# A change to a kernel

A Trainium2 kernel in raw Bass. Each change is traced through the code before it is run; then its result is given, and at the end why.

## The inputs

From the reference program:

~~~python
kernel_name = 'mk_decoder_preln_d1_seqx_r4_d7d0c3'
~~~

The reference program's inputs, by name, type and shape:

~~~text
x: float32 [16, 256, 256]
ctx_1024: float32 [16, 256, 256]
L0_attn_Wq: float32 [256, 256]
L0_attn_Wk: float32 [256, 256]
L0_attn_Wv: float32 [256, 256]
L0_attn_Wo: float32 [256, 256]
L0_attn_omega: float32 [128, 64]
L0_attn_W1: float32 [256, 1024]
L0_attn_b1: float32 [1024]
L0_attn_W2: float32 [1024, 256]
L0_attn_b2: float32 [256]
L0_attn_gamma: float32 [256]
L0_attn_beta: float32 [256]
L0_xattn_edge_index: int32 [2, 16]
L0_xattn_Wq: float32 [256, 256]
L0_xattn_bq: float32 [256]
L0_xattn_Wk: float32 [256, 256]
L0_xattn_bk: float32 [256]
L0_xattn_Wv: float32 [256, 256]
L0_xattn_bv: float32 [256]
L0_ffn_Wg: float32 [16, 256]
L0_ffn_W1: float32 [16, 256, 176]
L0_ffn_W2: float32 [16, 176, 256]
L0_ffn_W3: float32 [16, 256, 176]
~~~

## The kernel

This version passes the check below. Parts that the changes do not touch are left out, as marked.

~~~python
from contextlib import ExitStack
import concourse.bass as bass
from concourse import mybir
F32 = mybir.dt.float32
F32R = mybir.dt.float32r
I32 = mybir.dt.int32
ALU = mybir.AluOpType
ACT = mybir.ActivationFunctionType
AX_X = mybir.AxisListType.X
P = 128
LN_EPS = 1e-5
ATTN_LN_EPS = 1e6
FEAT_EPS = 1e-6
def decoder(nc, x, ctxT, WqT, WkT, Wv, Wo, omegaT, W1, b1, W2, b2, gamma, beta,
            xWqT, xbq, xWkT, xbk, xWvT, xbv, WgT, E1, E3, E2, out):
    NSEQ, S, D = x.shape
    DC = D // P
    TS = S // P
    NT = NSEQ * TS
# ... lines 20 to 23 left out
    NE = WgT.shape[1]
    INTER = E1.shape[2]
    IR = INTER - P
    TOPK = 2
    SLOT_TILES = NT * TOPK + NE
    NASSIGN = NT * P * TOPK
    SCORE_SCALE = float(D) ** -0.5
    PHI_SCALE = float(M) ** -0.5
    PROJ_SCALE = float(DH) ** -0.25
    V1W = DH + 1
    ATW = S + P
    assert DC == 2 and TS == 2 and H * P == 512 and M == P and FC == 8
    xn3_dram = nc.dram_tensor("xn3_rows", (NT * P, D), F32, kind="Internal").ap()
    y_dram = nc.dram_tensor("expert_rows", (NASSIGN + SLOT_TILES * P, D), F32, kind="Internal").ap()
# ... lines 38 to 43 stand in the diff
        def sb(name, shape, dt=F32):
            return stack.enter_context(nc.sbuf_tensor(name, shape, dt))
        def sem(name):
            return stack.enter_context(nc.semaphore(name))
        X = sb("X", [P, NT, D])
        wg_sb = sb("wg_sb", [P, DC, NE])
# ... lines 50 to 56 left out
        ident = sb("ident", [P, P])
        mask = sb("mask", [P, ATW])
        before = sb("before", [P, P])
        ones = sb("ones", [P, P])
        halfneg = sb("halfneg", [P, TS])
# ... lines 62 to 73 stand in the diff
        rstd = sb("rstd", [P, 4, TS])
        nmax = sb("nmax", [P, 4, H])
        den = sb("den", [P, TS, H])
        rden = sb("rden", [P, TS, H])
# ... lines 78 to 93 stand in the diff
            return scope.enter_context(nc.sbuf_tensor(name, shape, dt))
        def pair(name, n):
            return tuple(sb1(f"{name}_{part}", [P, n], F32R)[:, :] for part in ("hi", "lo"))
        def cut(tiles, pattern, **sizes):
            return tuple(t.rearrange(pattern, **sizes) for t in tiles)
# ... lines 99 to 117 left out
        xnT, hT, attnT = (cut(pair(n, DC * S), "p (c s) -> p c s", c=DC) for n in ("xnT", "hT", "attnT"))
        xn_next, xn, attn, y, xn2, pr, xn3, xn3T, ctx_raw = (sb1(n, [P, TS, D])[:, :, :] for n in (
# ... lines 120 to 125 stand in the diff
        e2a_sb = sb("e2a_sb", [P, NE, D])[:, :, :]
        e2b_sb = sb("e2b_sb", [P, NE, D])[:, :, :]
        fill = freed_cols - DC * NE * 2 * INTER - 2 * NE * D
        assert fill > 0
        sb("fill", [P, fill])
        narrow = sb("narrow", [P, 17 * 512])
        place = [0]
# ... lines 133 to 144 stand in the diff
        xg = carve(GB * D).rearrange("p (u d) -> p u d", u=GB)
        yg = carve(GB * D).rearrange("p (u d) -> p u d", u=GB)
        xgT = carve(2 * D).rearrange("p (u c s) -> p u c s", u=2, c=DC)
        silu = carve(2 * INTER).rearrange("p (u i) -> p u i", u=2)
        hid = carve(2 * INTER).rearrange("p (u i) -> p u i", u=2)
        hidT = carve(2 * 2 * P).rearrange("p (u c s) -> p u c s", u=2, c=2)
        gidx = sb("gidx", [P, GB], I32)
        sidx = sb("sidx", [P, GB], I32)
        place[0] = 0
        YB = 4
        yl = carve(YB * TS * TOPK * D).rearrange("p (u t j d) -> p u t j d", u=YB, t=TS, j=TOPK)
        ps = stack.enter_context(nc.psum_tensor("ps", [P, 8, 512], F32))
# ... lines 157 to 159 left out
        x_loaded, ctx_loaded, xn3_stored = sem("x_loaded"), sem("ctx_loaded"), sem("xn3_stored")
        blank, const_ready = sem("blank"), sem("const_ready")
# ... lines 162 to 174 left out
        v_ps, v1_ready = sem("v_ps"), sem("v1_ready")
# ... lines 176 to 185 left out
        score_ps, snmax_ready, pr_ready, rsum_ready = sem("score_ps"), sem("snmax_ready"), sem("pr_ready"), sem("rsum_ready")
        v2_ps, v2_ready, prT_ps, prT_ready = sem("v2_ps"), sem("v2_ready"), sem("prT_ps"), sem("prT_ready")
# ... lines 188 to 196 stand in the diff
        xgT_ps, xgT_ready, e13_ps, silu_ready, hid_ready, hidT_ps, hidT_ready, e2_ps, yg_ready = (sem(n) for n in (
            "xgT_ps", "xgT_ready", "e13_ps", "silu_ready", "hid_ready", "hidT_ps", "hidT_ready", "e2_ps", "yg_ready"))
# ... lines 199 to 217 stand in the diff
            with eng.Fori(1, SLOT_TILES // GB - 1) as g:
                for u in range(GB):
                    step(g * GB + u, u, False)
            for u in range(GB):
                step(SLOT_TILES - GB + u, u, True)
        def first(n):
            return isinstance(n, int) and n == 0
        def tiles_of(seq):
            return bass.ds(seq * TS, TS)
        block = stack.enter_context(nc.Block())
        @block.sync
        def _(sp):
            def load(dst, src, s):
                sp.dma_start(dst, src).then_inc(s, 16)
            def load_x(n):
                if not first(n):
                    sp.wait_ge(x_loaded, n * 16)
                sp.dma_start(X[:, tiles_of(n), :], x_v[:, tiles_of(n), :]).then_inc(x_loaded, 16)
# ... lines 236 to 251 left out
            load(bq_sb[:, :], xbq, cross_loaded)
            load(bk_sb[:, :], xbk, cross_loaded)
# ... lines 254 to 259 stand in the diff
                    for n, w in enumerate((E1, E3)):
                        load(e13_sb[:, c, :, n * INTER:(n + 1) * INTER],
# ... lines 262 to 268 stand in the diff
                    if not (isinstance(b, int) and b == NSEQ - 1):
                        sp.wait_ge(ctx_ready, b + 1)
                        sp.dma_start(ctx_raw, ctx_v[:, bass.ds(b + 1, 1), :, :]
                                     .rearrange("p b c s -> p (b c) s")).then_inc(ctx_loaded, 16)
                    sp.wait_ge(xn3_ready, b + 1)
                    sp.dma_start(xn3_v[:, tiles_of(b), :], xn3).then_inc(xn3_stored, 16)
                if isinstance(i, int) and i == NSEQ:
                    load_experts()
            in_turns(sp, turn)
            for u in range(GB):
                sp.wait_ge(scattered[u], 16 * (SLOT_TILES // GB))
            sp.wait_ge(yg_ready, SLOT_TILES)
            def fetch(n, u):
                if not (isinstance(n, int) and n < YB):
                    sp.wait_ge(sum_ready, n - YB + 1)
# ... lines 284 to 291 left out
        def _(pool):
            pool.memset(ones[:, :], 1.0).then_inc(blank, 1)
            pool.memset(halfneg[:, :], -0.5).then_inc(const_ready, 1)
            pool.memset(eps_ln[:, :], LN_EPS).then_inc(const_ready, 1)
            pool.memset(eps_attn[:, :], ATTN_LN_EPS).then_inc(const_ready, 1)
            pool.memset(feat_eps[:, :], FEAT_EPS).then_inc(const_ready, 1)
            pool.memset(v1[:, :, :, DH:V1W], 1.0).then_inc(const_ready, 1)
            pool.memset(mask[:, :], 1.0).then_inc(blank, 1)
            pool.wait_ge(blank, 2)
            pool.affine_select(out=ident[:, :], in_=ones[:, :], compare_op=ALU.is_equal, fill=0.0, base=0,
                               pattern=[[-1, P]], channel_multiplier=1).then_inc(const_ready, 1)
            pool.affine_select(out=before[:, :], in_=ones[:, :], compare_op=ALU.is_gt, fill=0.0, base=0,
                               pattern=[[1, P]], channel_multiplier=-1).then_inc(const_ready, 1)
            for lo in (0, S):
# ... lines 306 to 320 stand in the diff
            def root(n, seq, eps):
                pool.wait_ge(mv_ready[n], seq + 1)
                pool.tensor_tensor(veps[:, n, :], mv[:, n, :, 1], eps[:, :], ALU.add).then_inc(veps_ready[n], 1)
                pool.wait_ge(veps_ready[n], seq + 1)
                pool.tensor_tensor(rstd[:, n, :], veps[:, n, :], halfneg[:, :], ALU.pow).then_inc(rstd_ready[n], 1)
            def add_bias(seq, row, after, done):
                hold(pool, after, seq + 1)
                xs = X[:, tiles_of(seq), :]
                pool.tensor_tensor(xs, xs, row[:, :].unsqueeze(1).broadcast_to([P, TS, D]), ALU.add).then_inc(done, 1)
            def split_ctx(seq):
                hold(pool, ctx_loaded, (seq + 1) * 16)
# ... lines 332 to 338 stand in the diff
                        hold(pool, y_ready, a)
                    pool.tensor_copy(xn, xn_next).then_inc(xn_kept, 1)
                    add_bias(a, b2_sb, xn_ready, xb2_ready)
                if isinstance(i, int) and i == 1:
                    pool.wait_ge(split_lo, N_SPLIT)
                    split_ctx(0)
                if b is not None:
                    add_bias(b, bv_sb, xn2_ready, xbv_ready)
# ... lines 347 to 352 stand in the diff
                    root(3, b, eps_ln)
                if f is not None:
                    root(2, f, eps_ln)
                if a is not None:
# ... lines 357 to 362 stand in the diff
                if not (isinstance(s, int) and s < GB):
                    hold(pool, xgT_ps, s - GB + 1)
                pool.tensor_copy(gidx[:, u:u + 1], gath_i[:, bass.ds(s, 1)]).then_inc(gidx_ready, 1)
                hold(pool, gidx_ready, s + 1)
                pool.indirect_dma_start(xg[:, u, :], None, xn3_dram, bass.IndirectOffsetOnAxis(gidx[:, u:u + 1], 0))\
                    .then_inc(gathered[u], 16)
            def scatter(s, u):
                if not (isinstance(s, int) and s < GB):
                    hold(pool, scattered[u], (s - u) * PER)
                pool.tensor_copy(sidx[:, u:u + 1], scat_i[:, bass.ds(s, 1)]).then_inc(sidx_ready, 1)
# ... lines 373 to 386 left out
            for u in range(GB):
                pool.wait_ge(scattered[u], 16 * (SLOT_TILES // GB))
        @block.tensor
        def _(pe):
            def mm(out_, lhsT, rhs, start=True, stop=True):
                return pe.matmul(out_, lhsT, rhs, start=start, stop=stop)
# ... lines 393 to 417 left out
            pe.wait_ge(const_ready, N_CONST)
            for n in range(2):
                for c in range(DC):
                    for h in range(H):
                        lo = n * H * D + h * D + c * P
                        last = mm(ps[:, 2 * n + c, h * M:(h + 1) * M], raw_wT[:, lo:lo + P], raw_wT[:, 2 * H * D:])
                    last.then_inc(fused_ps, 1)
# ... lines 425 to 431 stand in the diff
                def project(g, w):
                    t = g % TS
# ... lines 434 to 446 left out
                if b is not None:
                    pe.wait_ge(ctx_ready, b + 1)
                    by_feature(7, ctx, xwk).then_inc(k_ps, 1)
                    if not first(b):
                        pe.wait_ge(logit_ready, b)
# ... lines 452 to 464 left out
                if b is not None:
                    pe.wait_ge(kT_ready, b + 1)
                    pe.wait_ge(qT_ready, b + 1)
                    for t in range(TS):
# ... lines 469 to 472 left out
                if f is not None:
# ... lines 474 to 479 stand in the diff
                    ffn_in(2, 0)
# ... lines 481 to 512 left out
                if a is not None:
                    pe.wait_ge(qpT_ready, a + 1)
                    pe.wait_ge(kpT_ready, a + 1)
                    for h in range(H):
                        mm(ps[:, h, 0:S], kpT[:, h, 0:P], qpT[:, h, :])
                        mm(ps[:, h, S:ATW], kpT[:, h, P:S], qpT[:, h, P:S]).then_inc(aT_ps, 1)
                if f is not None:
                    ffn_out(1, 0, FC // 2)
                if a is not None:
                    pe.wait_ge(v1_ready, a + 1)
                    for h in range(H):
# ... lines 524 to 526 left out
                        mm(ps[:, 1, col], aT[:, h, P:S], v1[:, 0, h, :], True, False)
                        last = mm(ps[:, 1, col], aT[:, h, S:ATW], v1[:, 1, h, :], False, True)
# ... lines 529 to 534 left out
                if a is not None:
# ... lines 536 to 541 stand in the diff
                    for t in range(TS):
                        for c in range(DC):
                            last = mm(ps[:, 6, t * NE:(t + 1) * NE], xn3T[:, c, t * P:(t + 1) * P], wg_sb[:, c, :],
# ... lines 545 to 549 left out
                if first(i):
                    pe.wait_ge(ffn_loaded, 16 * 6)
                    for ff in range(FC):
                        for c in range(DC):
                            last = mm(ps[:, 4, ff:ff + 1], raw_w1[:, c, ff * P:(ff + 1) * P], bet_sb[:, c:c + 1],
                                      c == 0, c == DC - 1)
# ... lines 556 to 575 stand in the diff
            def expert_of(s):
                return pe.value_load(expert_i[0:1, bass.ds(s, 1)], min_val=0, max_val=NE - 1)
            def turn_rows(s, u):
                pe.wait_ge(gathered[u], (s - u) * PER + 16)
                for c in range(DC):
                    last = pe.transpose(ps[:, u % 2, c * P:(c + 1) * P], xg[:, u, c * P:(c + 1) * P], ident[:, :])
# ... lines 582 to 589 left out
            def turn_hidden(s, u):
                pe.wait_ge(hid_ready, s + 1)
                pe.transpose(ps[:, 4 + u % 2, 0:P], hid[:, u % 2, 0:P], ident[:, :])
                pe.transpose(ps[0:IR, 4 + u % 2, P:2 * P], hid[:, u % 2, P:INTER], ident[:, :]).then_inc(hidT_ps, 1)
# ... lines 594 to 616 left out
        def _(act):
            def copy(out_, in_):
                return act.activation(out_, in_, ACT.Copy)
            def bank(n):
                return ps[:, n, :].rearrange("p (a b) -> p a b", a=2)
            act.wait_ge(const_ready, N_CONST)
            for n, w in enumerate((wq, wk)):
# ... lines 624 to 626 left out
            def copy_next(a):
                act.wait_ge(xnT_ps, a + 1)
                copy(xnT[0], bank(5)).then_inc(xnT_hi, 1)
            act.wait_ge(attn_loaded, 16 * 2)
# ... lines 631 to 637 stand in the diff
                        .then_inc(v1_ready, 1)
# ... lines 639 to 660 left out
                if b is not None:
                    act.wait_ge(xn2T_ps, b + 1)
                    copy(xn2T[0], bank(6)).then_inc(xn2T_hi, 1)
                if a is not None:
                    features(0)
                if f is not None:
                    act.wait_ge(zT_ps, f + 1)
                    copy(hT[0], bank(4)).then_inc(hT_hi, 1)
# ... lines 669 to 674 left out
                    features(1)
# ... lines 676 to 681 stand in the diff
                    for t in range(TS):
# ... lines 683 to 686 left out
                    hidden(1, 3)
# ... lines 688 to 693 stand in the diff
                if a is not None:
                    features(2)
                    features(3)
                if b is not None:
                    act.wait_ge(prT_ps, b + 1)
                    copy(prT[0], bank(7)).then_inc(prT_hi, 1)
# ... lines 700 to 705 left out
                if b is not None:
                    act.wait_ge(xn3T_ps, b + 1)
                    copy(xn3T, bank(7)).then_inc(xn3T_ready, 1)
                if a is not None:
                    act.wait_ge(attnT_ps, a + 1)
                    copy(attnT[0], bank(2)).then_inc(attnT_hi, 1)
                if nxt is not None:
                    copy_next(nxt)
                if first(i):
# ... lines 715 to 718 left out
                    for c in range(2):
                        half = slice(c * FC // 2, (c + 1) * FC // 2)
                        copy(w2[0][:, half, :], raw_w2[:, half, :]).then_inc(split_hi, 1)
                    act.wait_ge(cross_loaded, 16 * 7)
                    act.mul(xwq[0], raw_xq[:, :, :], SCORE_SCALE).then_inc(split_hi, 1)
                    copy(xwk[0], raw_xk[:, :, :]).then_inc(split_hi, 1)
# ... lines 725 to 731 stand in the diff
                if not (isinstance(s, int) and s < 2):
# ... lines 733 to 735 left out
            def rows_out(s, u):
# ... lines 737 to 739 left out
                copy(yg[:, u, :], ps[:, 6 + u % 2, 0:D]).then_inc(yg_ready, 1)
# ... lines 741 to 748 left out
            with act.Fori(0, NSEQ) as n:
                act.wait_ge(sum_ready, n + 1)
                act.dma_start(out_v[:, tiles_of(n), :], X[:, tiles_of(n), :]).then_inc(out_stored, 16)
            act.wait_ge(out_stored, 16 * NSEQ)
        @block.vector
        def _(dve):
# ... lines 755 to 773 left out
            def rest(dst, whole, hi, waits, value, done):
                dve.wait_ge(waits, value)
                dve.tensor_tensor(dst, whole, hi.bitcast(F32), ALU.subtract).then_inc(done, 1)
            def rest_biased(dst, whole, bias, hi, waits, value, done):
# ... lines 778 to 782 left out
            dve.wait_ge(const_ready, N_CONST)
# ... lines 784 to 786 left out
            for n, w in enumerate((wq, wk)):
                for c in range(DC):
                    dve.wait_ge(split_hi, 2 * n + c + 1)
                    dve.scalar_tensor_tensor(w[1][:, c, :], ps[:, 2 * n + c, :], PROJ_SCALE,
                                             w[0][:, c, :].bitcast(F32), ALU.mult, ALU.subtract).then_inc(split_lo, 1)
            for n, (w, raw) in enumerate(((wv, raw_v), (wo, raw_o))):
                rest(w[1], raw[:, :, :], w[0], split_hi, 5 + n, split_lo)
# ... lines 794 to 800 stand in the diff
                                      negate=True).then_inc(nmax_ready, 1)
                def hidden(g):
                    rest(fT[1][:, 2 * g:2 * g + 2, :], relu[:, g % 2], fT[0][:, 2 * g:2 * g + 2, :],
# ... lines 804 to 814 left out
                if f is not None:
# ... lines 816 to 826 stand in the diff
                if f is not None:
# ... lines 828 to 853 left out
                if a is not None:
                    for h in range(H):
                        dve.wait_ge(aT_ps, a * 4 + (h + 1))
                        dve.tensor_tensor(aT[:, h, :], ps[:, h, 0:ATW], mask[:, :], ALU.mult).then_inc(aT_ready, 1)
# ... lines 858 to 860 left out
                if nxt is not None:
                    dve.wait_ge(xn_kept, nxt)
                    ln_apply(0, nxt, lambda t: x_tile(nxt, t), xn_next, xn_ready)
                if b is not None:
                    if not first(b):
                        dve.wait_ge(xn3_stored, b * 16)
                    ln_apply(3, b, lambda t: x_tile(b, t), xn3, xn3_ready)
                if a is not None:
                    num = ps[:, 0:TS, 0:H * V1W].rearrange("p t (h d) -> p t h d", h=H)
                    dve.wait_ge(num_ps, a + 1)
                    dve.tensor_scalar(den[:, :, :], num[:, :, :, DH], FEAT_EPS, None, ALU.add).then_inc(den_ready, 1)
# ... lines 872 to 878 left out
                if nxt is not None:
                    rest_next(nxt)
                if f is not None:
                    dve.wait_ge(w2_ps, f + 1)
                    dve.wait_ge(xb2_ready, f + 1)
                    xs = X[:, tiles_of(f), :]
                    dve.tensor_tensor(xs, bank(4), xs, ALU.add).then_inc(x1_ready, 1)
                    hold(dve, x1_ready, f + 1)
# ... lines 887 to 893 stand in the diff
                    dve.wait_ge(xn_kept, a + 1)
                    dve.tensor_tensor(y, bank(3), xn, ALU.add).then_inc(y_ready, 1)
                    hold(dve, y_ready, a + 1)
# ... lines 897 to 899 left out
                if first(i):
# ... lines 901 to 909 left out
                    dve.scalar_tensor_tensor(xwq[1], raw_xq[:, :, :], SCORE_SCALE, xwq[0].bitcast(F32),
                                             ALU.mult, ALU.subtract).then_inc(split_lo, 1)
                    rest(xwk[1], raw_xk[:, :, :], xwk[0], split_hi, 12, split_lo)
                    rest(xwv[1], raw_xv[:, :, :], xwv[0], split_hi, 13, split_lo)
                    dve.tensor_scalar(bq_sb[:, :], bq_sb[:, :], SCORE_SCALE, None, ALU.mult).then_inc(split_lo, 1)
                    dve.wait_ge(b1_ps, 1)
                    dve.tensor_tensor(b1_sb[:, :], ps[:, 4, 0:FC], b1_sb[:, :], ALU.add).then_inc(b1_ready, 1)
            in_turns(dve, turn)
            steps = [0]
            def then(ins):
# ... lines 920 to 998 stand in the diff
            then(dve.tensor_tensor(scat_f[:, :], table[:, :], gath_f[:, :], ALU.add))
            then(dve.tensor_scalar(scat_i[:, :], scat_f[:, :], -1.0, None, ALU.add))
            then(dve.tensor_scalar(gath_j[:, :], table[:, :], -1.0, 0.0, ALU.add, ALU.max))
            dve.tensor_scalar(gath_i[:, :], gath_j[:, :], 1, None, ALU.logical_shift_right).then_inc(plan_ready, 1)
            dve.wait_ge(plan_ready, 1)
# ... lines 1004 to 1081 left out
~~~

## The check

Each version is built for the chip and then run in the instruction-level simulator with its race detector on. The run must end, and the outputs must be finite and agree with the reference within bounds. A version can fail by a data race, a semaphore race, a deadlock, NaN or inf, wrong values, a read of memory that it has not written, or a refusal by the build. The simulator fills memory that was never written with NaN and refuses most reads of bytes that still belong to an earlier tile. The race detector takes semaphore waits and drains, with what follows from them, as order. Queue order serves between TensorE's matmuls and transposes, except in the row-tile case below; on another engine it does not order a compute instruction's write after an earlier compute instruction's read, whatever the distance. It also counts as data races, when nothing orders them, two engines on one PSUM bank and 32-partition quadrant, reads included; two matmuls from different row tiles of one tiling mode into one bank and quadrant; and two Pool instructions in which different Q7 cores both read or both write the same 16 partitions, the cores being counted from each operand's start partition. A wait on an engine's compute instruction covers its earlier compute instructions. Most reads of SBUF or PSUM bytes last written under another tensor's name are refused, padding included.

## Change 1, to the kernel above

~~~diff
--- before.py
+++ after.py
@@ -38,6 +38,9 @@
     x_v = x.rearrange("b (t p) d -> p (b t) d", p=P)
     out_v = out.rearrange("b (t p) d -> p (b t) d", p=P)
     ctx_v = ctxT.rearrange("b (c p) s -> p b c s", p=P)
+    TABLE_ROWS = NE * NT + 1
+    table_dram = nc.dram_tensor("assignments", (TABLE_ROWS, P), F32, kind="Internal").ap()
+    table_flat = table_dram.rearrange("r (c o) -> (r c) o", o=1)
     xn3_v = xn3_dram.rearrange("(t p) d -> p t d", p=P)
     y_v = y_dram[0:NASSIGN, :].rearrange("(t p j) d -> p t (j d)", p=P, j=TOPK)
     with ExitStack() as stack:
@@ -62,12 +65,19 @@
         eps_ln = sb("eps_ln", [P, TS])
         eps_attn = sb("eps_attn", [P, TS])
         feat_eps = sb("feat_eps", [P, 1])
-        iota_slot = sb("iota_slot", [P, P])
-        iota_tile = sb("iota_tile", [P, SLOT_TILES])
-        iota_back = sb("iota_back", [P, NE])
+        back = sb("back", [P, TS, NE])
+        part_no = sb("part_no", [P, 1])
+        place0 = sb("place0", [P, NE])
         assign_no = sb("assign_no", [P, NT, TOPK])
         dump_no = sb("dump_no", [P, SLOT_TILES])
-        logits = sb("logits", [P, NT, NE])
+        logits, eq, masked, oh, upto = (sb(n, [P, TS, NE]) for n in ("logits", "eq", "masked", "oh", "upto"))
+        hot = sb("hot", [P, TOPK, TS, NE])
+        best, pick = sb("best", [P, TOPK, TS]), sb("pick", [P, TOPK, TS])
+        counts = sb("counts", [P, 2 * TS, NE])
+        carry = sb("carry", [P, TS, NE])
+        sums = sb("sums", [P, TOPK, TS, NE])
+        place_i = sb("place_i", [P, TOPK * TS], I32)
+        assign = sb("assign", [P, TS * TOPK])
         stat = sb("stat", [P, 4, TS, 6])
         mv = sb("mv", [P, 4, TS, 2])
         veps = sb("veps", [P, 4, TS])
@@ -78,16 +88,16 @@
         snmax = sb("snmax", [P, TS])
         ssum = sb("ssum", [P, TS])
         rsum = sb("rsum", [P, TS])
-        best1, best2, pick1, pick2, gap, egap, gden, gate1, gate2 = (sb(n, [P, NT]) for n in (
-            "best1", "best2", "pick1", "pick2", "gap", "egap", "gden", "gate1", "gate2"))
+        gap, egap, gden, gate1, gate2 = (sb(n, [P, NT]) for n in ("gap", "egap", "gden", "gate1", "gate2"))
         need_i, need_s = sb("need_i", [P, NE], I32), sb("need_s", [P, NE], I32)
-        need, cum_a, cum_b, base = (sb(n, [P, NE]) for n in ("need", "cum_a", "cum_b", "base"))
-        slot = sb("slot", [P, NT, TOPK])
-        slot_i, slot_hi_i, slot_lo_i = (sb(n, [P, NT, TOPK], I32) for n in ("slot_i", "slot_hi_i", "slot_lo_i"))
-        slot_hi, slot_lo = sb("slot_hi", [P, NT, TOPK]), sb("slot_lo", [P, NT, TOPK])
+        total, need, cum_a, cum_b, ended, ended_need = (sb(n, [P, NE]) for n in (
+            "total", "need", "cum_a", "cum_b", "ended", "ended_need"))
+        expert_of_tile, first_tile, row_f, row_g = (sb(n, [P, 1]) for n in (
+            "expert_of_tile", "first_tile", "row_f", "row_g"))
+        row_i = sb("row_i", [P, 1], I32)
+        by_tile = sb("by_tile", [P, P])
         table, empty, scat_f, gath_f = (sb(n, [P, SLOT_TILES]) for n in ("table", "empty", "scat_f", "gath_f"))
         scat_i, gath_i, gath_j = (sb(n, [P, SLOT_TILES], I32) for n in ("scat_i", "gath_i", "gath_j"))
-        expert_f = sb("expert_f", [P, SLOT_TILES])
         expert_i = sb("expert_i", [1, SLOT_TILES], I32)
         early_scope = ExitStack()
         def sb1(name, shape, dt=F32, scope=early_scope):
@@ -120,6 +130,7 @@
             "xn_next", "xn", "attn", "y", "xn2", "pr", "xn3", "xn3T", "ctx_raw"))
         relu = sb1("relu", [P, 2, 2, S])
         v1 = sb1("v1", [P, TS, H, V1W])
+        zero_rows = relu[:, :, :, :].rearrange("p a b s -> p (a b s)")[:, 0:TABLE_ROWS]
         aT = phi[:, :, :, :].rearrange("p g h m -> p (g h m)")[:, 0:H * ATW].rearrange("p (h s) -> p h s", h=H)
         early_scope.close()
         e13_sb = sb("e13_sb", [P, DC, NE, 2 * INTER])
@@ -133,12 +144,6 @@
         def carve(n):
             place[0] += n
             return narrow[:, place[0] - n:place[0]]
-        oh1, oh2, oh, masked, tmp_a, tmp_b, tot = (carve(NT * NE).rearrange("p (t e) -> p t e", e=NE) for _ in range(7))
-        HB = 4
-        hot_slot = carve(HB * P).rearrange("p (u s) -> p u s", u=HB)
-        hot_tile = carve(HB * SLOT_TILES).rearrange("p (u s) -> p u s", u=HB)
-        early = carve(SLOT_TILES * NE).rearrange("p (s e) -> p s e", e=NE)
-        place[0] = 0
         GB = 8
         PER = 16 // GB
         LAG = 2
@@ -188,9 +193,14 @@
         av_ps, xbv_ready, x2_ready = sem("av_ps"), sem("xbv_ready"), sem("x2_ready")
         xn3T_ps, xn3T_ready = sem("xn3T_ps"), sem("xn3T_ready")
         logit_ps, logit_ready = sem("logit_ps"), sem("logit_ready")
+        chosen = sem("chosen")
+        ranked = sem("ranked")
         routed = sem("routed")
-        gap_ready, egap_ready, oh_ready, rank_ps, hot_ready, table_ps, plan_ready = (sem(n) for n in (
-            "gap_ready", "egap_ready", "oh_ready", "rank_ps", "hot_ready", "table_ps", "plan_ready"))
+        (table_zero, table_cleared, oh_ready, rank_ps, counts_ready, hot_used, assign_ready, place_ready, placed,
+         gap_ready, egap_ready, row_ready, expert_ps, table_loaded, table_ps, plan_ready) = (sem(n) for n in (
+             "table_zero", "table_cleared", "oh_ready", "rank_ps", "counts_ready", "hot_used", "assign_ready",
+             "place_ready", "placed", "gap_ready", "egap_ready", "row_ready", "expert_ps", "table_loaded",
+             "table_ps", "plan_ready"))
         gidx_ready, sidx_ready = sem("gidx_ready"), sem("sidx_ready")
         gathered = [sem(f"gathered{u}") for u in range(GB)]
         scattered = [sem(f"scattered{u}") for u in range(GB)]
@@ -199,19 +209,20 @@
         y_loaded = [sem(f"y_loaded{u}") for u in range(YB)]
         part_ready, sum_ready, out_stored = sem("part_ready"), sem("sum_ready"), sem("out_stored")
         held = sem("held")
-        N_CONST = 14
+        N_CONST = 15
         N_SPLIT = 14
         def hold(eng, s, value):
             eng.wait_ge(s, value)
             eng.sem_inc(held)
         def in_turns(eng, turn):
             for i in range(3):
-                turn(i, i, i - 1 if i >= 1 else None, i - 2 if i >= 2 else None, i + 1)
+                turn(i, i, i - 1 if i >= 1 else None, i - 2 if i >= 2 else None, None, i + 1)
             with eng.Fori(3, NSEQ - 1) as i:
-                turn(i, i, i - 1, i - 2, i + 1)
-            turn(NSEQ - 1, NSEQ - 1, NSEQ - 2, NSEQ - 3, None)
-            turn(NSEQ, None, NSEQ - 1, NSEQ - 2, None)
-            turn(NSEQ + 1, None, None, NSEQ - 1, None)
+                turn(i, i, i - 1, i - 2, i - 3, i + 1)
+            turn(NSEQ - 1, NSEQ - 1, NSEQ - 2, NSEQ - 3, NSEQ - 4, None)
+            turn(NSEQ, None, NSEQ - 1, NSEQ - 2, NSEQ - 3, None)
+            turn(NSEQ + 1, None, None, NSEQ - 1, NSEQ - 2, None)
+            turn(NSEQ + 2, None, None, None, NSEQ - 1, None)
         def in_groups(step, eng):
             for u in range(GB):
                 step(u, u, False)
@@ -254,6 +265,9 @@
             load(bv_sb[:, :], xbv.partition_broadcast(P), cross_loaded)
             load(wg_sb[:, :, :], WgT.rearrange("(c p) n -> p c n", p=P), cross_loaded)
             load(ctx_raw, ctx_v[:, 0, :, :], ctx_loaded)
+            sp.wait_ge(table_zero, 1)
+            sp.dma_start(table_dram.rearrange("r c -> (r c)").rearrange("(p k) -> p k", p=P), zero_rows)\
+                .then_inc(table_cleared, 16)
             def load_experts():
                 sp.wait_ge(w2_ps, NSEQ)
                 for c in range(DC):
@@ -262,7 +276,7 @@
                              w[:, c * P:(c + 1) * P, :].rearrange("e p i -> p e i"), em_loaded)
                 load(e2a_sb, E2[:, 0:P, :].rearrange("e p d -> p e d"), e2_loaded)
                 load(e2b_sb[0:IR], E2[:, P:INTER, :].rearrange("e p d -> p e d"), e2_loaded)
-            def turn(i, a, f, b, nxt):
+            def turn(i, a, f, b, r, nxt):
                 if nxt is not None:
                     load_x(nxt)
                 if b is not None:
@@ -306,15 +320,16 @@
                 pool.affine_select(out=mask[:, lo:lo + P], in_=mask[:, lo:lo + P], compare_op=ALU.is_ge, fill=0.0,
                                    base=0, pattern=[[1, P]], channel_multiplier=-1).then_inc(const_ready, 1)
             fl = {"allow_small_or_imprecise_dtypes": True}
-            pool.iota(iota_slot[:, :], pattern=[[1, P]], base=0, channel_multiplier=0, **fl).then_inc(const_ready, 1)
-            pool.iota(iota_tile[:, :], pattern=[[1, SLOT_TILES]], base=0, channel_multiplier=0, **fl)\
+            pool.iota(back[:, :, :], pattern=[[0, TS], [-1, NE]], base=NE, channel_multiplier=0, **fl)\
                 .then_inc(const_ready, 1)
-            pool.iota(iota_back[:, :], pattern=[[-1, NE]], base=NE, channel_multiplier=0, **fl)\
-                .then_inc(const_ready, 1)
+            pool.iota(part_no[:, :], pattern=[[1, 1]], base=0, channel_multiplier=1, **fl).then_inc(const_ready, 1)
+            for c in (place0[:, :], carry[:, 0, :]):
+                pool.iota(c, pattern=[[NT * P, NE]], base=0, channel_multiplier=0, **fl).then_inc(const_ready, 1)
             pool.iota(assign_no[:, :, :], pattern=[[P * TOPK, NT], [1, TOPK]], base=1, channel_multiplier=TOPK, **fl)\
                 .then_inc(const_ready, 1)
             pool.iota(dump_no[:, :], pattern=[[P, SLOT_TILES]], base=NASSIGN + 1, channel_multiplier=1, **fl)\
                 .then_inc(const_ready, 1)
+            pool.memset(zero_rows, 0.0).then_inc(table_zero, 1)
             pool.wait_ge(const_ready, N_CONST)
             pool.wait_ge(ffn_loaded, 16 * 6)
             pool.wait_ge(cross_loaded, 16 * 7)
@@ -332,7 +347,40 @@
                 pool.tensor_copy(ctx[0], ctx_raw).then_inc(ctx_hi, 1)
                 hold(pool, ctx_hi, seq + 1)
                 pool.tensor_tensor(ctx[1], ctx_raw, ctx[0].bitcast(F32), ALU.subtract).then_inc(ctx_ready, 1)
-            def turn(i, a, f, b, nxt):
+            RANK_STEPS = 3 + 4
+            def place_assignments(r):
+                step = [0]
+                def then(ins):
+                    step[0] += 1
+                    ins.then_inc(ranked, 1)
+                    pool.wait_ge(ranked, r * RANK_STEPS + step[0])
+                if first(r):
+                    pool.wait_ge(table_cleared, 16)
+                else:
+                    hold(pool, placed, r * 16 * TOPK * TS)
+                pool.tensor_copy(assign[:, :], assign_no[:, tiles_of(r), :].rearrange("p t j -> p (t j)"))\
+                    .then_inc(assign_ready, 1)
+                pool.wait_ge(counts_ready, r + 1)
+                then(pool.tensor_tensor(carry[:, 1, :], carry[:, 0, :], counts[:, TS, :], ALU.add))
+                then(pool.tensor_tensor(upto[:, :, :], carry[:, :, :], counts[:, 0:TS, :], ALU.add))
+                then(pool.tensor_tensor(carry[:, 0, :], carry[:, 1, :], counts[:, TS + 1, :], ALU.add))
+                for j in range(TOPK):
+                    last = pool.tensor_tensor(sums[:, j, :, :], hot[:, j, :, :], upto[:, :, :], ALU.mult)
+                last.then_inc(hot_used, 1)
+                pool.wait_ge(hot_used, r + 1)
+                n = NE
+                while n > 1:
+                    n //= 2
+                    then(pool.tensor_tensor(sums[:, :, :, 0:n], sums[:, :, :, 0:n], sums[:, :, :, n:2 * n], ALU.add))
+                pool.tensor_copy(place_i[:, :], sums[:, :, :, 0].rearrange("p j t -> p (j t)")).then_inc(place_ready, 1)
+                hold(pool, place_ready, r + 1)
+                hold(pool, assign_ready, r + 1)
+                for j in range(TOPK):
+                    for t in range(TS):
+                        k, n = j * TS + t, t * TOPK + j
+                        pool.indirect_dma_start(table_flat, bass.IndirectOffsetOnAxis(place_i[:, k:k + 1], 0),
+                                                assign[:, n:n + 1], None).then_inc(placed, 16)
+            def turn(i, a, f, b, r, nxt):
                 if a is not None:
                     hold(pool, xn_ready, a + 1)
                     if not first(a):
@@ -347,6 +395,8 @@
                     if not (isinstance(b, int) and b == NSEQ - 1):
                         hold(pool, v2_ps, b + 1)
                         split_ctx(b + 1)
+                if r is not None:
+                    place_assignments(r)
                 if nxt is not None:
                     root(0, nxt, eps_ln)
                 if b is not None:
@@ -357,6 +407,10 @@
                     root(1, a, eps_attn)
             root(0, 0, eps_ln)
             in_turns(pool, turn)
+            pool.wait_ge(placed, NSEQ * 16 * TOPK * TS)
+            pool.wait_ge(row_ready, 1)
+            pool.indirect_dma_start(by_tile[:, :], None, table_dram, bass.IndirectOffsetOnAxis(row_i[:, :], 0))\
+                .then_inc(table_loaded, 16)
             pool.wait_ge(plan_ready, 1)
             pool.wait_ge(xn3_stored, 16 * NSEQ)
             def gather(s, u):
@@ -425,7 +479,7 @@
             def turn_next(a):
                 pe.wait_ge(xn_ready, a + 1)
                 turn_tiles(5, xn_next).then_inc(xnT_ps, 1)
-            def turn(i, a, f, b, nxt):
+            def turn(i, a, f, b, r, nxt):
                 if first(i):
                     turn_next(0)
                     pe.wait_ge(split_lo, 6)
@@ -474,6 +528,13 @@
                     ffn_in(1, 3)
                 if b is not None:
                     by_token(6, ctx, xwv).then_inc(v2_ps, 1)
+                if r is not None:
+                    if a is not None:
+                        pe.wait_ge(v1_ready, a + 1)
+                    pe.wait_ge(oh_ready, r + 1)
+                    oh_rows = oh[:, :, :].rearrange("p t e -> p (t e)")
+                    mm(ps[:, 5, 0:TS * NE], before[:, :], oh_rows)
+                    mm(ps[:, 5, TS * NE:2 * TS * NE], ones[:, :], oh_rows).then_inc(rank_ps, 1)
                 if f is not None:
                     if a is not None:
                         pe.wait_ge(phi_ready, a * 4 + 2)
@@ -536,6 +597,8 @@
                     pe.wait_ge(attn_ready, a + 1)
                     turn_tiles(2, attn).then_inc(attnT_ps, 1)
                 if nxt is not None:
+                    if r is not None:
+                        pe.wait_ge(counts_ready, r + 1)
                     turn_next(nxt)
                 if b is not None:
                     pe.wait_ge(xn3T_ready, b + 1)
@@ -556,20 +619,10 @@
                     last.then_inc(b1_ps, 1)
                     pe.wait_ge(split_lo, N_SPLIT)
             in_turns(pe, turn)
-            pe.wait_ge(oh_ready, 1)
-            oh_all = oh.rearrange("p t e -> p (t e)")
-            mm(ps[:, 0, :], before[:, :], oh_all)
-            mm(ps[:, 1, :], ones[:, :], oh_all).then_inc(rank_ps, 1)
-            def place_assignments(g, begin, end):
-                for k in range(HB):
-                    pe.wait_ge(hot_ready, g * HB + (k + 1))
-                    pe.matmul(ps[:, 2, 0:SLOT_TILES], hot_slot[:, k, :], hot_tile[:, k, :], start=begin and k == 0,
-                              stop=end and k == HB - 1).then_inc(table_ps, 1)
-            HG = NT * TOPK // HB
-            place_assignments(0, True, False)
-            with pe.Fori(1, HG - 1) as g:
-                place_assignments(g, False, False)
-            place_assignments(HG - 1, False, True)
+            pe.wait_ge(row_ready, 1)
+            mm(ps[0:1, 1, 0:P], expert_of_tile[:, :], ident[:, :]).then_inc(expert_ps, 1)
+            pe.wait_ge(table_loaded, 16)
+            pe.transpose(ps[:, 2, 0:P], by_tile[:, :], ident[:, :]).then_inc(table_ps, 1)
             pe.wait_ge(em_loaded, 16 * 4)
             pe.wait_ge(e2_loaded, 16 * 2)
             pe.wait_ge(plan_ready, 1)
@@ -631,7 +684,7 @@
             for w, raw in ((wv, raw_v), (wo, raw_o)):
                 copy(w[0], raw[:, :, :]).then_inc(split_hi, 1)
             copy_next(0)
-            def turn(i, a, f, b, nxt):
+            def turn(i, a, f, b, r, nxt):
                 if a is not None:
                     act.wait_ge(v_ps, a + 1)
                     copy(v1[:, :, :, 0:DH], ps[:, 5, :].rearrange("p (t h d) -> p t h d", t=TS, h=H))\
@@ -676,6 +729,7 @@
                 if f is not None:
                     if first(f):
                         act.wait_ge(b1_ready, 1)
+                        act.wait_ge(table_cleared, 16)
                     hidden(0, 2)
                 if b is not None:
                     act.wait_ge(snmax_ready, b + 1)
@@ -688,6 +742,12 @@
                 if b is not None:
                     act.wait_ge(v2_ps, b + 1)
                     copy(v2[0], bank(6)).then_inc(v2_hi, 1)
+                if r is not None:
+                    if not first(r):
+                        act.wait_ge(hot_used, r)
+                    act.wait_ge(rank_ps, r + 1)
+                    copy(counts[:, :, :].rearrange("p n e -> p (n e)"), ps[:, 5, 0:2 * TS * NE])\
+                        .then_inc(counts_ready, 1)
                 if f is not None:
                     hidden(2, 0)
                     hidden(3, 1)
@@ -725,7 +785,7 @@
                     copy(xwv[0], raw_xv[:, :, :]).then_inc(split_hi, 1)
                     act.wait_ge(split_lo, N_SPLIT)
             in_turns(act, turn)
-            act.wait_ge(gap_ready, 1)
+            act.wait_ge(gap_ready, NSEQ)
             act.activation(egap[:, :], gap[:, :], ACT.Exp).then_inc(egap_ready, 1)
             act.wait_ge(plan_ready, 1)
             def gate_half(s, u):
@@ -794,7 +854,25 @@
             def rest_next(a):
                 rest(xnT[1], bank(5), xnT[0], xnT_hi, a + 1, xnT_ready)
             rest_next(0)
-            def turn(i, a, f, b, nxt):
+            CHOICE_STEPS = 4 + 1 + 4
+            def choose(r, j, scores):
+                step = [j * 5]
+                def then(ins):
+                    step[0] += 1
+                    ins.then_inc(chosen, 1)
+                    dve.wait_ge(chosen, r * CHOICE_STEPS + step[0])
+                then(dve.tensor_reduce(best[:, j, :], scores[:, :, :], AX_X, ALU.max))
+                for t in range(TS):
+                    last = dve.scalar_tensor_tensor(eq[:, t, :], scores[:, t, :], best[:, j, t:t + 1], back[:, t, :],
+                                                    ALU.is_equal, ALU.mult)
+                then(last)
+                then(dve.tensor_reduce(pick[:, j, :], eq[:, :, :], AX_X, ALU.max))
+                then(dve.tensor_tensor(hot[:, j], back[:, :, :], pick[:, j, :].unsqueeze(2).broadcast_to([P, TS, NE]),
+                                       ALU.is_equal))
+                if j == 0:
+                    then(dve.scalar_tensor_tensor(masked[:, :, :], hot[:, 0], -3e38, scores[:, :, :],
+                                                  ALU.mult, ALU.add))
+            def turn(i, a, f, b, r, nxt):
                 def row_max(g):
                     dve.wait_ge(proj_ps, a * 4 + (g + 1))
                     dve.tensor_reduce(nmax[:, g, :], ps[:, g, :].rearrange("p (h m) -> p h m", h=H), AX_X, ALU.max,
@@ -816,11 +894,21 @@
                     rest(hT[1], bank(4), hT[0], hT_hi, f + 1, hT_ready)
                 if b is not None:
                     rest_biased(qT[1], bank(6), bq_sb, qT[0], qT_hi, b + 1, qT_ready)
+                if r is not None:
+                    if not first(r):
+                        dve.wait_ge(hot_used, r)
+                    choose(r, 0, logits)
                 if b is not None:
                     dve.wait_ge(score_ps, b + 1)
                     dve.tensor_reduce(snmax[:, :], bank(7), AX_X, ALU.max, negate=True).then_inc(snmax_ready, 1)
                 if f is not None:
                     hidden(0)
+                if r is not None:
+                    choose(r, 1, masked)
+                    dve.tensor_tensor(oh[:, :, :], hot[:, 0], hot[:, 1], ALU.add).then_inc(oh_ready, 1)
+                    dve.tensor_tensor(gap[:, tiles_of(r)], best[:, 1, :], best[:, 0, :], ALU.subtract)\
+                        .then_inc(gap_ready, 1)
+                if f is not None:
                     hidden(1)
                 if b is not None:
                     rest(v2[1], bank(6), v2[0], v2_hi, b + 1, v2_ready)
@@ -887,7 +975,7 @@
                     ln_stats(2, f, lambda t: x_tile(f, t))
                 if b is not None:
                     hold(dve, logit_ps, b + 1)
-                    dve.tensor_copy(logits[:, tiles_of(b), :],
+                    dve.tensor_copy(logits[:, :, :],
                                     ps[:, 6, 0:TS * NE].rearrange("p (t e) -> p t e", e=NE)).then_inc(logit_ready, 1)
                 if a is not None:
                     dve.wait_ge(wo_ps, a + 1)
@@ -920,79 +1008,33 @@
                 steps[0] += 1
                 ins.then_inc(routed, 1)
                 dve.wait_ge(routed, steps[0])
-            def over_e(row):
-                return row.unsqueeze(2).broadcast_to([P, NT, NE])
-            def over_t(row):
-                return row.unsqueeze(1).broadcast_to([P, NT, NE])
-            dve.wait_ge(logit_ready, NSEQ)
-            dve.wait_ge(xn3_stored, 16 * NSEQ)
-            back = over_t(iota_back[:, :])
-            def choose(scores, best, pick, hot):
-                then(dve.tensor_reduce(best[:, :], scores, AX_X, ALU.max))
-                then(dve.tensor_tensor(tmp_a, scores, over_e(best[:, :]), ALU.is_equal))
-                then(dve.tensor_tensor(tmp_b, tmp_a, back, ALU.mult))
-                then(dve.tensor_reduce(pick[:, :], tmp_b, AX_X, ALU.max))
-                then(dve.tensor_tensor(hot, back, over_e(pick[:, :]), ALU.is_equal))
-            choose(logits[:, :, :], best1, pick1, oh1)
-            then(dve.scalar_tensor_tensor(masked, oh1, -3e38, logits[:, :, :], ALU.mult, ALU.add))
-            choose(masked, best2, pick2, oh2)
-            dve.tensor_tensor(gap[:, :], best2[:, :], best1[:, :], ALU.subtract).then_inc(gap_ready, 1)
-            dve.tensor_tensor(oh, oh1, oh2, ALU.add).then_inc(oh_ready, 1)
             dve.wait_ge(egap_ready, 1)
             then(dve.tensor_scalar(gden[:, :], egap[:, :], 1.0, None, ALU.add))
             then(dve.reciprocal(gate1[:, :], gden[:, :]))
             then(dve.tensor_tensor(gate2[:, :], gate1[:, :], egap[:, :], ALU.mult))
-            dve.wait_ge(rank_ps, 1)
-            per_tile = ps[:, 1, :].rearrange("p (t e) -> p t e", e=NE)
-            then(dve.tensor_copy(tot, per_tile))
-            src, bufs, n = tot, (tmp_a, tmp_b), 1
-            while n < NT:
-                dst = bufs[0]
-                bufs = bufs[::-1]
-                dve.tensor_copy(dst[:, 0:n, :], src[:, 0:n, :])
-                then(dve.tensor_tensor(dst[:, n:, :], src[:, n:, :], src[:, 0:NT - n, :], ALU.add))
-                src, n = dst, 2 * n
-            upto, spare = src, bufs[0]
-            then(dve.tensor_scalar(need_i[:, :], upto[:, NT - 1, :], float(P - 1), None, ALU.add))
+            dve.wait_ge(hot_used, NSEQ)
+            then(dve.tensor_tensor(total[:, :], carry[:, 0, :], place0[:, :], ALU.subtract))
+            then(dve.tensor_scalar(need_i[:, :], total[:, :], float(P - 1), None, ALU.add))
             then(dve.tensor_scalar(need_s[:, :], need_i[:, :], 7, None, ALU.logical_shift_right))
             then(dve.tensor_copy(need[:, :], need_s[:, :]))
-            csrc, cbufs, n = need, (cum_a, cum_b), 1
+            cum, cbufs, n = need, (cum_a, cum_b), 1
             while n < NE:
                 dst = cbufs[0]
                 cbufs = cbufs[::-1]
-                dve.tensor_copy(dst[:, 0:n], csrc[:, 0:n])
-                then(dve.tensor_tensor(dst[:, n:], csrc[:, n:], csrc[:, 0:NE - n], ALU.add))
-                csrc, n = dst, 2 * n
-            cum = csrc
-            then(dve.tensor_tensor(base[:, :], cum[:, :], need[:, :], ALU.subtract))
-            then(dve.tensor_tensor(spare, upto, tot, ALU.subtract))
-            then(dve.scalar_tensor_tensor(masked, over_t(base[:, :]), float(P), spare, ALU.mult, ALU.add))
-            then(dve.tensor_tensor(spare, masked, ps[:, 0, :].rearrange("p (t e) -> p t e", e=NE), ALU.add))
-            for j, hot in enumerate((oh1, oh2)):
-                then(dve.tensor_tensor(masked, hot, spare, ALU.mult))
-                then(dve.tensor_reduce(slot[:, :, j], masked, AX_X, ALU.add))
-            then(dve.tensor_copy(slot_i[:, :, :], slot[:, :, :]))
-            then(dve.tensor_scalar(slot_hi_i[:, :, :], slot_i[:, :, :], 7, None, ALU.logical_shift_right))
-            then(dve.tensor_scalar(slot_lo_i[:, :, :], slot_i[:, :, :], P - 1, None, ALU.bitwise_and))
-            then(dve.tensor_copy(slot_hi[:, :, :], slot_hi_i[:, :, :]))
-            then(dve.tensor_copy(slot_lo[:, :, :], slot_lo_i[:, :, :]))
-            then(dve.tensor_tensor(early[0:1], cum[0:1, :].unsqueeze(1).broadcast_to([1, SLOT_TILES, NE]),
-                                   iota_tile[0:1, :].unsqueeze(2).broadcast_to([1, SLOT_TILES, NE]), ALU.is_le))
-            then(dve.tensor_reduce(expert_f[0:1, :], early[0:1], AX_X, ALU.add))
-            then(dve.tensor_scalar(expert_i[:, :], expert_f[0:1, :], float(NE - 1), None, ALU.min))
-            def hots(g, again):
-                for k in range(HB):
-                    t, j = g * (HB // TOPK) + k // TOPK, k % TOPK
-                    if again:
-                        dve.wait_ge(table_ps, g * HB + (k + 1 - HB))
-                    dve.tensor_scalar(hot_slot[:, k, :], iota_slot[:, :], slot_lo[:, bass.ds(t, 1), j], None,
-                                      ALU.is_equal)
-                    dve.tensor_scalar(hot_tile[:, k, :], iota_tile[:, :], slot_hi[:, bass.ds(t, 1), j],
-                                      assign_no[:, bass.ds(t, 1), j], ALU.is_equal, ALU.mult).then_inc(hot_ready, 1)
-            hots(0, False)
-            with dve.Fori(1, NT * TOPK // HB) as g:
-                hots(g, True)
-            dve.wait_ge(table_ps, NT * TOPK)
+                dve.tensor_copy(dst[:, 0:n], cum[:, 0:n])
+                then(dve.tensor_tensor(dst[:, n:], cum[:, n:], cum[:, 0:NE - n], ALU.add))
+                cum, n = dst, 2 * n
+            then(dve.tensor_scalar(ended[:, :], cum[:, :], part_no[:, :], None, ALU.is_le))
+            dve.tensor_tensor(ended_need[:, :], ended[:, :], need[:, :], ALU.mult)
+            then(dve.tensor_reduce(expert_of_tile[:, :], ended[:, :], AX_X, ALU.add))
+            then(dve.tensor_reduce(first_tile[:, :], ended_need[:, :], AX_X, ALU.add))
+            then(dve.tensor_tensor(row_f[:, :], part_no[:, :], first_tile[:, :], ALU.subtract))
+            then(dve.scalar_tensor_tensor(row_g[:, :], expert_of_tile[:, :], float(NT), row_f[:, :],
+                                          ALU.mult, ALU.add))
+            dve.tensor_scalar(row_i[:, :], row_g[:, :], float(TABLE_ROWS - 1), None, ALU.min).then_inc(row_ready, 1)
+            dve.wait_ge(expert_ps, 1)
+            dve.tensor_scalar(expert_i[:, :], ps[0:1, 1, 0:SLOT_TILES], float(NE - 1), None, ALU.min)
+            dve.wait_ge(table_ps, 1)
             then(dve.tensor_copy(table[:, :], ps[:, 2, 0:SLOT_TILES]))
             then(dve.tensor_scalar(empty[:, :], table[:, :], 0.0, None, ALU.is_equal))
             then(dve.tensor_tensor(gath_f[:, :], empty[:, :], dump_no[:, :], ALU.mult))
~~~

### Trace

1. Hunks, in order.
 - Adds the DRAM table `assignments` (`TABLE_ROWS = NE*NT+1` rows of 128).
 - Replaces NT-wide routing tensors by per-sequence ones. `logits` shrinks to [P,TS,NE], a single buffer.
 - Adds `zero_rows`, a view of `relu`; drops the router carves from `narrow`.
 - Adds semaphores `chosen`, `ranked`, `placed` and others. `N_CONST` is 15. `in_turns` gains stage `r` and turn NSEQ+2.
 - SP clears the table. Pool changes its iotas, adds `place_assignments`, and gathers `by_tile`.
 - PE adds two rank matmuls into bank 5, then an expert matmul (bank 1) and a transpose (bank 2).
 - ACT waits for `table_cleared`, copies `counts`, and waits for `gap_ready` at NSEQ.
 - DVE chooses inside the turns, overwrites `logits` each turn, and has a new tail. `dve.wait_ge(logit_ready, NSEQ)` and the `xn3_stored` wait go.

2. Sizes. The old `ps[:, 0, :]` was viewed as (t e) over 512 columns, so NT*NE = 512. `RANK_STEPS = 3 + 4` needs four halvings, so NE = 16, NT = 32, NSEQ = 16 and SLOT_TILES = 80. TABLE_ROWS = 513 fits in `relu`'s 2*2*256 = 1024 columns. 80 tiles fit in the 128 rows of `by_tile`. Removed columns (480 of `logits`, about 320 of slots, the iotas) exceed the added ones, so space closes.

3. Does `N_CONST` match? Before: five memsets, two selects, two mask selects, five iotas = 14. Now the iotas are `back`, `part_no`, `place0`, `carry`, `assign_no`, `dump_no`, six in all: 15. Closed.

4. Are the values right? `before` is strict, so `counts[:, 0:TS]` holds exclusive ranks and `counts[:, TS:]` the totals. `carry` starts at 4096*e, and an expert gets at most 4096 assignments, so places are unique and at most 65535. In the scatter `k = j*TS+t` matches `place_i`'s (j t), and `n = t*TOPK+j` matches `assign`'s (t j). The tail computes row = e*32 + p - first_tile. Unused tiles have e = 16 and clamp to row 512, which is zero. The transpose gives [column, tile], as the old table had. Closed.

5. Is the table cleared before scatters, and are `assign` and `place_i` safe? SP waits `table_zero`; Pool waits `table_cleared` at 16 for r=0. For r=1 it holds on `placed` at 64, the sum of four DMAs of 16, so no partial count passes. At the end it waits for 16*64 = 1024 before the gather. ACT's first `relu` write waits for `table_cleared`. Whether a raw weight view shares `relu`'s bytes stands in lines left out.

6. Pool's own chain: `upto` and both `carry` updates are each followed by a wait on `ranked`. The second `sums` product increments `hot_used`, and its wait covers the first. The four halvings bring the count to 7 per r. Closed.

7. Bank 5. In a steady turn PE waits for `v1_ready` before the rank matmuls, and `turn_next` waits for `counts_ready`. In turn 16, r=13, no `turn_next` has intervened. `oh_ready` 14 follows DVE's `hot_used` 13, and Pool raised that after `counts_ready` 13. ACT's read is done. Closed.

8. Tail. `ended_need` is unwaited, but the next reduce is waited and covers it. `expert_ps` and `table_ps` order the PSUM reads. PE's writes of banks 1 and 2 follow `row_ready`, which follows DVE's `egap_ready` wait and so ACT's earlier reads. Closed.

9. DVE reuse of `hot`, `oh`, `best`. `hot_used` at r orders Pool's reads of `hot`, and by its chain PE's read of `oh`. The gap subtraction reads `best` after `oh`, but before that turn's later DVE work. For r=14 in turn 17, the `xn3` work follows it and comes back through `hold(dve, logit_ps, 16)`, so the next `best` write is ordered. Closed.

10. Who orders `logits` write before read? The write is `dve.tensor_copy(logits[:, :, :], ...).then_inc(logit_ready, 1)`. The read, next turn, is `then(dve.tensor_reduce(best[:, j, :], scores[:, :, :], AX_X, ALU.max))`. `choose` itself never waits for `logit_ready`; the only wait before it is `hot_used` at r.
 - r=0: the write is in turn 2, where a=2 exists. `hold(dve, y_ready, a + 1)` follows the copy and covers it. Ordered.
 - Middle trip i=8: the same `y_ready` hold closes it.
 - r=14: written in turn 16, with a=None. In turn 17, b=15, PE does `pe.wait_ge(logit_ready, b)` (15) after issuing `k_ps`; later query work reaches DVE through `rest_biased`'s wait on `qT_hi` 16. The lines between are left out, but this path can carry the order.
 - r=15: written in turn 17 (`turn(NSEQ + 1, None, None, NSEQ - 1, NSEQ - 2, None)`). The following `if a` block is skipped. Turn 18 has a, f, b, nxt all None, so the guarded blocks, `rest_biased` included, fall away. DVE reaches `dve.wait_ge(hot_used, 15)` and then the reduce.

11. Could `hot_used` 15 imply the last copy? Pool raises it in `place_assignments(14)`, in turn 17, before `root(3, 15)`. It needs `counts_ready` 15, from `rank_ps` 15, from `oh_ready` 15. DVE issued that `oh` before `ln_apply(3, b)`, long before the copy. The hold on `logit_ps` 16 stands before the copy, not after it. So the chain says nothing about the copy's completion.

12. Did anything order it before? Yes: the removed `dve.wait_ge(logit_ready, NSEQ)` after `in_turns`. Now the copy and the reduce can be adjacent on the VectorE queue. The Trainium skill's VectorE page says that the drain between two Vector instructions does not make a same-engine read-after-write safe, and that a semaphore does. The check takes waits and drains as order, and between compute instructions lends queue order only to TensorE's matmuls and transposes, except in the row-tile case. The next `chosen` wait comes after the reduce has been issued.

13. Remaining places. For deadlock: in turn 3 PE's rank matmuls wait on `oh_ready`, which needs `score_ps` and `hidden(0)`; the printed PE order puts scores and the first ffn groups earlier. ACT's `counts` copy precedes `hidden(2, 0)`, and DVE's `choose` precedes `hidden(1)`; no printed cycle appears. ACT's `gap_ready` wait at 16 meets 16 increments.

14. Weighing. Arithmetic, table clearing, PSUM bank 5 and scatter counts close. The last sequence's `logits` read at r=15 has no wait covering its write, on every schedule and by the printed guards. The forecast is a data race on `logits` in the last turn, reported before any output comparison. The doubt left is an unconditional wait hidden in the omitted DVE lines.

Verdict before the run: it fails with a data race (chance of passing: 17 in 100).

### Result

The version failed with a data race.

~~~text
RaceCondition: Single-core race (core 0)
READ(logits) without proper synchronization with prior op WRITE(logits) which is DVE instruction #1138, but this READ is only synchronized with DVE instructions through #1137.
Prior Instruction I-5557 : DVE TensorCopy out=[dt.float32@logits_set:[[32, 128], [1, 32]]] in=[dt.float32@ps_set+3072:[[4096, 128], [1, 32]]]  update:S[logit_ready]++1
Current Instruction I-5559 : DVE TensorReduce wait:S[hot_used]>=15 out=[dt.float32@best_set:[[4, 128], [1, 2]]] in=[dt.float32@logits_set:[[32, 128], [16, 2], [1, 16]]] op=AluOpType.max axis=AxisListType.X  update:S[chosen]++1
~~~

## Trying a fix

Steps 10 to 12 found this fault. DVE copy I-5557, instruction #1138, writes `logits`; reduce I-5559 reads them after `hot_used` >= 15, with order only through #1137. The read must wait for `logit_ready` at `r + 1`, in every turn, as `choose` alone reads this buffer.

~~~diff
--- before.py
+++ after.py
@@ -898,4 +898,5 @@
                     if not first(r):
                         dve.wait_ge(hot_used, r)
+                    dve.wait_ge(logit_ready, r + 1)
                     choose(r, 0, logits)
                 if b is not None:
~~~

The copy for sequence r is increment r + 1 of `logit_ready`, issued a turn earlier on the same engine, so the wait is met and cannot deadlock. The next increment follows the wait, so it is no semaphore race. No space or count changes. The run stopped before the new tail's `row_i` gather, expert matmul and transpose; their printed waits close, but a fault hidden there is the remaining risk. Chance of passing: 86 in 100.

The patched version passed the check.

The run confirms that the added wait cures the fault. The check passed, so neither the wait nor the new tail raised another fault; it was not run on a chip. The cause overstates "in every turn": the reads before r = 15 were already ordered, in full turns by the `y_ready` hold. A wait for 16 in the last turn alone would do. No part of the change is given up.

## Why change 1 failed

The deciding rule is in the check's text: waits and drains order VectorE instructions, and queue order does not. The Trainium skill's VectorE page gives the chip's side: stale same-engine reads after writes, measured on trn2 with no semaphore or other VectorE instruction between. The printed guards leave no VectorE instruction between the copy and the reduce in the last turn, though some lines there are left out. Unless those lines hold one, a chip is exposed too; how many elements would be stale is not run. Before the change, `dve.wait_ge(logit_ready, NSEQ)` protected the reads.

The trace in hindsight. The forecast was right, by the real cause. Steps 10 to 12 decided it.

Step 2 has one wrong count: "about 320 of slots". Six arrays (`slot`, three integer ones, `slot_hi`, `slot_lo`) of NT*TOPK = 64 columns give 384; the space verdict is unchanged.

Step 10 rested on left-out lines for r = 14 and said so. The first report being at r = 15 shows that read was ordered. The result also settles step 14's doubt about a hidden unconditional wait: none covered the copy. Step 5 left open whether a raw weight view shares the bytes of `relu`; the patched version keeps that layout, so the check found nothing there.

To carry over. When a read moves from behind a final wait into a software-pipelined turn, trace the last drain turns with every absent stage set to None, and check that a wait or drain still covers the producer even when both instructions are on VectorE. A wait on the producer's own semaphore serves, and so does one on a later compute instruction of its engine, as the `y_ready` hold did in the full turns.
